# A change to a kernel

A Trainium2 kernel in raw Bass. Each change is traced through the code before it is run; then its result is given, and at the end why.

## The inputs

From the reference program:

~~~python
kernel_name = 'mk_xattn_seq_d4_seqx_r4_e2b37e'
~~~

The reference program's inputs, by name, type and shape:

~~~text
x: float32 [2, 1024, 256]
ctx_1024: float32 [2, 77, 256]
itok_BxS_0_255: int32 [2, 1024]
mask_Bx1x1xS2_if1: int32 [2, 1, 1, 77]
L0_xattn_w_qkv: float32 [256, 768]
L0_xattn_b_qkv: float32 [768]
L0_xattn_w_ckv: float32 [256, 512]
L0_xattn_b_ckv: float32 [512]
L0_xattn_g1: float32 [256]
L0_xattn_be1: float32 [256]
L0_xattn_g2: float32 [256]
L0_xattn_be2: float32 [256]
L0_xattn_gf: float32 [256]
L0_xattn_bf: float32 [256]
L0_xattn_w1: float32 [256, 1024]
L0_xattn_b1: float32 [1024]
L0_xattn_w2: float32 [1024, 256]
L0_xattn_b2: float32 [256]
L1_xattn_Wq: float32 [3, 256, 256]
L1_xattn_bq: float32 [3, 256]
L1_xattn_Wk: float32 [3, 256, 256]
L1_xattn_bk: float32 [3, 256]
L1_xattn_Wv: float32 [3, 256, 256]
L1_xattn_bv: float32 [3, 256]
L1_xattn_gamma: float32 [3, 256]
L1_xattn_beta: float32 [3, 256]
L1_xattn_Wff: float32 [3, 256, 256]
L1_xattn_bff: float32 [3, 256]
L2_xattn_gamma_q: float32 [256]
L2_xattn_gamma_kv: float32 [256]
L2_xattn_Wq: float32 [256, 256]
L2_xattn_Wk: float32 [256, 256]
L2_xattn_Wv: float32 [256, 256]
L2_xattn_Wo: float32 [256, 256]
L3_xattn_wv: float32 [16, 16]
L3_xattn_wk: float32 [16, 16]
L3_xattn_wq: float32 [16, 16]
L3_xattn_w_out: float32 [256, 256]
L3_xattn_b_out: float32 [256]
L3_xattn_g1: float32 [256]
L3_xattn_beta1: float32 [256]
L3_xattn_w_ff1: float32 [256, 1024]
L3_xattn_b_ff1: float32 [1024]
L3_xattn_w_ff2: float32 [1024, 256]
L3_xattn_b_ff2: float32 [256]
L3_xattn_g2: float32 [256]
L3_xattn_beta2: float32 [256]
~~~

## The kernel

This version passes the check below. Parts that the changes do not touch are left out, as marked.

~~~python
from contextlib import ExitStack
import concourse.bass as bass
from concourse import mybir
F32 = mybir.dt.float32
F32R = mybir.dt.float32r
BF16 = mybir.dt.bfloat16
I32 = mybir.dt.int32
ALU = mybir.AluOpType
ACT = mybir.ActivationFunctionType
AX = mybir.AxisListType
ds = bass.ds
B, T, D, F, SC = 2, 1024, 256, 1024, 77
# ... lines 13 to 15 left out
TB = T // P
CH = 512
# ... lines 18 to 20 left out
ROWS_L1 = ["bv0", "bv1", "bv2", "gamma0", "gamma1", "gamma2", "beta0", "beta1", "beta2", "bff0", "bff1", "bff2"]
# ... lines 22 to 30 left out
K_RUNS = [(0, 3), (1, 3), (2, 3)]
# ... lines 32 to 41 left out
        self.step, self.var_ready, self.std_ready, self.scale_ready, self.normed, self.weighted, self.finished = s
# ... lines 43 to 61 left out
class AttentionSems:
    def __init__(self, s):
# ... lines 64 to 68 left out
        self.triangle, self.second_summed = s[25:27]
# ... lines 70 to 94 left out
class ValueItem:
    def __init__(self, mms, p, row, g, dst):
        self.mms, self.p, self.row, self.g, self.dst = mms, p, row, g, dst
class KeyTile:
    def __init__(self, c, kind, j, diag, q0, first, last, index):
        self.c, self.kind, self.j, self.diag, self.q0 = c, kind, j, diag, q0
        self.first, self.last, self.index = first, last, index
# ... lines 102 to 114 left out
def program(nc, ctx, a, out):
    def sb(name, shape, dt=F32):
        return ctx.enter_context(nc.sbuf_tensor(name, shape, dt))
    def lasting(prefix, n):
        return [ctx.enter_context(nc.semaphore(f"{prefix}_{i}")) for i in range(n)]
    sets = [[ctx.enter_context(nc.semaphore(f"set{r}_{i}")) for i in range(SEMAPHORES)] for r in range(3)]
# ... lines 121 to 128 left out
    X = sb("x_res", [P, NT, D])
    Y = sb("y_tok", [P, NT * D])
    XT = sb("x_feat", [P, NT * D])
# ... lines 132 to 134 left out
    RB = sb("rows_odd", [P, len(ROWS_L1), D])
# ... lines 136 to 175 left out
    Y3 = Y[:, :].rearrange("p (t d) -> p t d", d=D)
# ... lines 177 to 195 left out
    def need(e, sem, value):
        if not (isinstance(value, int) and value <= 0):
            e.wait_ge(sem, value)
# ... lines 199 to 206 left out
    def row(R, names, name):
        return R[:, names.index(name), :]
# ... lines 209 to 223 left out
    def load_more(e):
        for w, name in ((W0.w1, "w1"), (W0.w2, "w2")):
            e.dma_start(w, kp(a[name])).then_inc(ld.w1c, 16)
        e.dma_start(RB[:, :, :], a["rows1"].partition_broadcast(P)).then_inc(ld.w1a, 16)
# ... lines 228 to 245 left out
    def load_pool(e):
# ... lines 247 to 257 left out
        for j in range(3):
            e.tensor_scalar(SHIFT[:, j:j + 1], POS[:, 0:1], -1.0, j - 1.0, ALU.mult, ALU.add)
# ... lines 260 to 269 left out
    def four(src3, c, p=P):
        return src3[0:p, 4 * c:4 * c + 4, :]
    def wide(r):
        return r.unsqueeze(1).broadcast_to([P, 4, D])
    def ln_steps(e, s, src, mode, eps, add=None, weighted=None, arrived=None):
        def statistics(c):
            if arrived is not None:
                e.wait_ge(arrived[c], 16)
            if add is not None:
                e.tensor_tensor(four(src, c), four(src, c), four(add, c), ALU.add)
                e.drain()
            for t in range(4 * c, 4 * c + 4):
                e.bn_stats(STATS[:, t, :], src[:, t, :])
            e.drain()
            for t in range(4 * c, 4 * c + 4):
                e.bn_aggr(MV[:, t, :], STATS[:, t, :])
            e.drain()
            v = slice(4 * c, 4 * c + 4)
            mean, var = MV[:, v, 0], MV[:, v, 1]
            if mode == "rms":
                e.tensor_tensor(VE[:, v], mean, mean, ALU.mult)
                e.drain()
                e.scalar_tensor_tensor(VE[:, v], VE[:, v], eps, var, ALU.add, ALU.add).then_inc(s.var_ready, 1)
            elif mode == "unbiased":
                e.tensor_scalar(VE[:, v], var, D / (D - 1.0), None, ALU.mult).then_inc(s.var_ready, 1)
            else:
                e.tensor_scalar(VE[:, v], var, eps, None, ALU.add).then_inc(s.var_ready, 1)
        def scales(c):
            v = slice(4 * c, 4 * c + 4)
            e.wait_ge(s.std_ready, c + 1)
            if mode == "unbiased":
                e.tensor_scalar(SD[:, v], SD[:, v], eps, None, ALU.add)
                e.drain()
            if mode == "rms":
                e.reciprocal(RS[:, v], SD[:, v]).then_inc(s.scale_ready, 1)
                return
            e.reciprocal(RS[:, v], SD[:, v])
            e.drain()
            e.scalar_tensor_tensor(NB[:, v], MV[:, v, 0], -1.0, RS[:, v], ALU.mult, ALU.mult).then_inc(s.scale_ready, 1)
        def add_bias(c):
            e.wait_ge(s.weighted, c + 1)
            e.tensor_tensor(four(weighted[0], c), four(weighted[0], c), wide(weighted[1]), ALU.add).then_inc(s.finished, 1)
        return statistics, scales, add_bias
    def ln_vector(e, s, src, mode, eps, add=None, weighted=None, arrived=None):
        statistics, scales, add_bias = ln_steps(e, s, src, mode, eps, add, weighted, arrived)
        for c in range(NC + 1):
            if c < NC:
                statistics(c)
            if c > 0:
                scales(c - 1)
            if weighted and c > 2:
                add_bias(c - 3)
        if weighted:
            for c in range(NC - 2, NC):
                add_bias(c)
    def ln_gpsimd(e, s, z, g, dst, chunks=range(NC)):
        for c in chunks:
            e.wait_ge(s.normed, c + 1)
            e.tensor_tensor(four(dst, c), four(z, c), wide(g), ALU.mult).then_inc(s.weighted, 1)
    def square_root(e, s, c):
        v = slice(4 * c, 4 * c + 4)
        e.wait_ge(s.var_ready, c + 1)
        e.activation(SD[:, v], VE[:, v], ACT.Sqrt).then_inc(s.std_ready, 1)
    def normalise(e, s, c, src, dst, mode):
# ... lines 334 to 337 left out
        z.then_inc(s.normed, 1)
# ... lines 339 to 435 left out
    def project_scalar(e, s, sections):
        def second(it, i):
# ... lines 438 to 440 left out
        for is_feature, it, i in in_order(sections):
# ... lines 442 to 447 left out
            if last is not None:
                second(*last)
            last = it, i
        second(*last)
    def project_vector(e, s, sections):
# ... lines 453 to 455 left out
        def value(v, i):
# ... lines 457 to 461 left out
            r = v.row[0:v.p, :].rearrange("p (h w) -> p h w", h=16)
# ... lines 463 to 547 left out
    def v_items(b, w, off, rowv, dst, ngroup, tile0):
        its = []
        for t in range(b * TB, (b + 1) * TB):
            mms = [(XTF[:, k, t * P:(t + 1) * P], w[:, k, off:off + D]) for k in range(KT)]
            its.append(ValueItem(mms=[(slice(0, D), mms)], p=P, row=rowv, g=ngroup,
                                       dst=dst[b, :, :, t % TB + tile0, :].rearrange("g p w -> p g w")))
        return its
    def vc_items(w, off, rowv, dst, ngroup, diag=False):
        its = []
        for b in range(B):
            lhs = [CTXT[:, k, b * SC:(b + 1) * SC] for k in range(KT)]
            if diag:
                mms = [(slice(k * P, (k + 1) * P), [(lhs[k], w)]) for k in range(KT)]
            else:
                mms = [(slice(0, D), [(lhs[k], w[:, k, off:off + D]) for k in range(KT)])]
            its.append(ValueItem(mms=mms, p=SC, row=rowv, g=ngroup,
                                       dst=dst[b, :, 0:SC, 0, :].rearrange("g p w -> p g w")))
        return its
    def attention(stage, dh, groups, ctx_keys=False, self_keys=False, causal=False, window=False, scale=1.0,
                  masked=False, query_mask=False, constants_kept=False, norm=None, twice=None):
        A = Attention(dh=dh, n=groups, ctx=ctx_keys, self_keys=self_keys, causal=causal, window=window, scale=scale,
                            masked=masked, query_mask=query_mask)
        A.sums = dh == 64 and self_keys
        A.s = sems(stage, AttentionSems, 27)
        A.nh = 4 if dh == 16 else 2
        A.slots = (3 if self_keys else 7) if dh == 16 else (2 if self_keys else 3)
        A.turn = 3
        A.loop = False
        A.ahead = 1 if self_keys else 2
        A.pairs = A.nh // 2
        A.tiles = []
        for c in range(2):
            n_self = 0 if not self_keys else 4 * (c + 1) if causal else TB
# ... lines 581 to 584 left out
            for i, (kind, j) in enumerate(keys):
                diag = causal and kind == "self" and j >= 4 * c
                A.tiles.append(KeyTile(c=c, kind=kind, j=j, diag=diag, q0=P * (j - 4 * c) if diag else 0,
                                               first=i == 0, last=i == len(keys) - 1, index=len(A.tiles)))
        A.triangles = 0
        for t in A.tiles:
            A.triangles += t.diag
            t.triangle = A.triangles
        A.nt = len(A.tiles)
        A.nt0 = sum(t.c == 0 for t in A.tiles)
        A.steps = A.nt * A.pairs
        A.chunks = []
        if ctx_keys and not window:
            n, size = A.nh * TB, 5 if self_keys else 6
            A.chunks += [("ctx", i, min(size, n - i), 0) for i in range(0, n, size)]
        if self_keys:
            products = [[(i, half)] for i in range(TB) for half in range(2)]
            if causal:
                products = [[(i, 0)] for i in range(3, TB)] + [[(7, 1)], [(0, 0), (2, 0)], [(4, 1), (6, 1)], [(1, 0), (5, 1)]]
            A.chunks += [("self", h, p, 0) for h in range(A.nh) for p in products]
        A.halved = self_keys and dh == 64
        A.norm, A.twice = norm, twice
        A.halves = [[i for i, (kind, h, of, _) in enumerate(A.chunks)
                     if (kind == "ctx" or of[0][0] < TB // 2) == (c == 0)] for c in range(2)]
        A.outs = ("E",) if dh == 16 else ("D", "E")
        A.parts = 3 if dh == 16 else 2
        A.work = [order(A, r) for r in range(-1, A.n + 1)]
        q_loads, kv_loads = (3, 4 * (ctx_keys + self_keys)) if dh == 16 else (3, 4)
        A.loads = q_loads + kv_loads * self_keys
        if dh == 64 and self_keys:
            A.loads = 4
        A.first_loads = (4 if dh == 16 else 7) * (not self_keys) + 4 * (dh == 64 and self_keys)
        A.constants_kept = constants_kept
        A.first_in_front = dh == 64
        return A
    def order(A, r):
# ... lines 621 to 628 left out
        if r == A.n:
            return [[("C", -1, 1)] + [("B", -1, 1)] * A.sums + [(w, -1, 1) for w in A.outs]]
        o = [[] for _ in range(A.nt + 1)]
        late = int(A.sums)
        if r > 0:
            o[0].append(("C", -1, 1))
            if A.sums:
# ... lines 636 to 641 left out
        span = A.nt + 1 if A.ahead == 2 else A.nt - 3
        if r == 0 and A.halved:
            start = A.nt0 - 2
# ... lines 645 to 651 left out
        o[min(A.nt0 + 1, A.nt)].insert(0, ("C", 0, 0))
        if A.sums:
            o[A.nt0 + 2].append(("B", 0, 0))
        o[min(A.nt0 + 2 + late, A.nt)] += [(w, 0, 0) for w in A.outs]
# ... lines 656 to 658 left out
    def numbered(A, i, r):
        def count(k):
            return sum(x[0] not in "CB" for items in A.work[k + 1] for x in items)
        first = sum(count(k) for k in range(-1, r))
        turn = sum(count(k + 1) for k in range(A.turn)) if A.loop else 0
        assert turn % 2 == 0
        n, res = 0, []
        for items in A.work[r + 1]:
            row = []
            for w, dg, k in items:
                row.append((w, dg, k, i * turn + (first + n), 6 + (first + n) % 2))
                n += w not in "CB"
            res.append(row)
# ... lines 672 to 714 left out
    def load_group(e, A, g, u, pieces=(0, 1, 2, 3), cols=slice(0, T)):
        sem = A.s.loaded[u]
        if A.dh == 16:
            q, k = slot16(A, u)
            row = 0
            for piece, ((q0, q1), (k0, k1)) in enumerate(zip(Q_RUNS, K_RUNS)):
                sl = slice(row, row + 16 * (q1 - q0))
                row = sl.stop
# ... lines 723 to 749 left out
    def load_context(e, A, piece):
# ... lines 751 to 755 left out
        elif A.dh == 16:
            k = slot16(A, 0)[1]
            row = sum(16 * (k1 - k0) for k0, k1 in K_RUNS[:piece])
            k0, k1 = K_RUNS[piece]
            e.dma_start(k[row:row + 16 * (k1 - k0), :, 0:SC],
# ... lines 761 to 783 left out
    def send_first_rows(e, A, c):
# ... lines 785 to 789 left out
        for part in range(A.parts):
            for h in range(A.nh):
                rows = slice(TB * h + 4 * c, TB * h + 4 * c + 4)
# ... lines 793 to 798 left out
    def attention_sync(e, A):
        s = A.s
        def load(g):
            if A is at3 and g == A.n // B:
                second_batch_stored(e)
            if g < A.n:
                need(e, s.pv_tile, (g - A.slots + 1) * A.nt)
# ... lines 806 to 843 left out
                qa, qb, ka, kb = (x.bitcast(F32) for x in slot64(A, u))
                fill(e, qb[64:96, :, :], 0.0)
                if A.self or u == 0:
                    if A.ctx:
                        fill(e, ka[:, :, :], 0.0)
                        fill(e, kb[0:64, :, :], 0.0)
                    fill(e, kb[64:96, :, :], 0.0)
                    fill(e, kb[64:66, :, 0:T if A.self else SC], 1.0)
        e.drain().then_inc(s.cleared, 1)
    def attention_gpsimd(e, A):
        s = A.s
# ... lines 855 to 873 stand in the diff
            e.wait_ge(A.s.denominated, 2 * r + t.c - 1)
            e.tensor_copy(total, p).then_inc(A.s.second_summed, 1)
        else:
            e.drain()
            e.tensor_tensor(total, total, p, ALU.add).then_inc(A.s.second_summed, 1)
    def triangle_gpsimd(e, A):
        for g in range(A.n):
            for t in A.tiles:
                for pair in range(A.pairs if t.diag else 0):
                    e.wait_ge(A.s.p_ready, g * A.steps + t.index * A.pairs + pair + 1)
                    p = PB[:, t.index % 2, pair, :, 0:P]
                    e.affine_select(out=p, in_=p, compare_op=ALU.is_ge, fill=0.0, base=0, pattern=[[0, 2], [1, P]],
                                    channel_multiplier=-1).then_inc(A.s.triangle, 1)
    def attention_chunk(e, A, w, dg, k, n, bank, i, r):
        s = A.s
        need(e, s.chunk_free, n - 1)
        if w in "AL":
# ... lines 891 to 896 left out
            if kind == "ctx":
                wide = SC if A.dh == 16 else SC + 1
                for j in range(qt):
                    hj, tj = divmod(h + j, TB)
                    add_mask = A.masked and A.dh == 16
                    o = PS[:, bank, j * 80:j * 80 + wide]
                    m = e.matmul(o, q[0:rows, hj, tj * P:(tj + 1) * P],
                                 keys[0:rows, head_of_k(A, r + dg, hj), 0:wide], start=True, stop=not add_mask, skip_group_check=True)
# ... lines 905 to 908 left out
            else:
                at = 0
                for qt, half in qt:
                    wide = min(CH, (qt + 1) * P - half * CH) if A.causal else CH
                    k0 = half * CH + (P if A.dh == 16 else 0)
                    m = e.matmul(PS[:, bank, at:at + wide], q[0:rows, h, qt * P:(qt + 1) * P],
                                 keys[0:rows, h, k0:k0 + wide], start=True, stop=True, skip_group_check=True)
                    at += wide
        elif w == "M":
            e.wait_ge(s.max_ready, i * A.turn + (r + dg + 1 + A.halved - k))
            m = e.transpose(PS[0:A.nh * TB, bank, 0:P], MX[:, 0:A.nh * TB], ID[:, :])
# ... lines 920 to 926 left out
    def attention_tensor(e, A):
# ... lines 928 to 930 left out
        def scores(t, pair, heads, i, r):
            st = t.index * A.pairs + pair
            if heads[0] == 0:
                need(e, s.gated if A.window else s.p_ready, (i * A.turn + r) * A.steps + (st - 1))
            for hh in heads:
                h, bank = 2 * pair + hh, 2 * (st % 2) + hh
                o = PS[:, bank, 0:CH - t.q0]
                qs = slice(t.c * CH + t.q0, (t.c + 1) * CH)
# ... lines 939 to 944 left out
                else:
                    qa, qb, ka, kb = slot64(A, slot_of(A, r))
                    ks = slice(t.j * P, (t.j + 1) * P)
# ... lines 948 to 950 left out
            if heads[-1] == 1:
                m.then_inc(s.s_ready, 1)
        def with_v(t, i, r):
            if t.diag:
                e.wait_ge(s.triangle, ((i * A.turn + r) * A.triangles + t.triangle) * A.pairs)
            else:
                e.wait_ge(s.p_ready, (i * A.turn + r) * A.steps + (t.index + 1) * A.pairs)
            if t.first:
                need(e, s.copied, (i * A.turn + r - 1) * 2 + (t.c + 1) if A.dh == 16 else (i * A.turn + r) * 2 + t.c)
            bank = 4 + t.c if A.dh == 16 else 4
            w = P // A.nh
            vt = t.j + (1 if t.kind == "self" and A.dh == 16 else 0)
            V = slot_v(A, r, slot_of(A, r))[:, vt * P:(vt + 1) * P].rearrange("p (h w) -> p h w", h=A.nh)
            for h in range(A.nh):
                m = e.matmul(PS[w * h:w * (h + 1), bank, t.q0:CH], V[:, h, :],
                             PB[:, t.index % 2, h // 2, h % 2, 0:CH - t.q0], start=t.first, stop=t.last,
                             skip_group_check=True)
# ... lines 968 to 975 stand in the diff
                             skip_group_check=True)
            m.then_inc(s.denominated, 1)
        def run(i, r):
            work = numbered(A, i, r)
            if A.window and 0 <= r < A.n:
                e.wait_ge(s.loaded[slot_of(A, r)], loaded_value(A, i, r))
            if r == A.n and A.sums:
                denominators(r - 1, 1)
            if r == -1 and A.first_in_front:
                return
            if r in (-1, A.n):
# ... lines 987 to 996 left out
            for idx in range(A.nt + 1):
                if A.sums and (idx == A.nt0 + 2 or (idx == 2 and r > 0)):
                    denominators(r - (idx == 2), int(idx == 2))
                pieces = []
                if A.halved and r == 0 and idx == A.nt0:
                    e.wait_ge(s.first_rows, 2 * 16 * A.parts * A.nh)
                if idx < A.nt and A.dh == 64:
                    pieces += [(scores, A.tiles[idx], 0, (h,)) for h in range(2)]
                elif idx < A.nt:
                    pieces += [(scores, A.tiles[idx], k, (0, 1)) for k in range(A.pairs)]
                if idx > 0:
                    pieces += [(with_v, A.tiles[idx - 1])]
                chunks = [x for x in work[idx] if x[0] not in "CB"]
# ... lines 1010 to 1014 left out
                        chunk(*x, i, r)
                    done = upto
        each_step(A, e, run)
    def norm_scalar(e, nm, idx):
        if idx == 6:
            for c in range(NC // B):
                square_root(e, nm, c)
        if idx > 7:
            t = idx - 8
            e.wait_ge(nm.scale_ready, t // 4 + 1)
            z = e.activation(Y3[:, t, :], X[:, t, :], ACT.Identity, scale=RS[:, t:t + 1], bias=NB[:, t:t + 1])
# ... lines 1026 to 1045 stand in the diff
                square_root(e, n2, c)
        if 6 <= idx < 10:
            normalise_pair(e, n2, (idx - 6) // 2, idx % 2, X, Y3)
    def twice_vector(e, n2, nf, idx):
        if idx in (1, 3):
            e.drain()
            attention_moments(e, n2, idx // 2)
        if idx == 5:
            for c in range(NC // B):
                scaling(e, n2, c)
        if idx in (9, 11):
            c = idx // 2 - 4
            e.wait_ge(n2.normed, 2 * c + 2)
            e.tensor_tensor(four(Y3, c), four(Y3, c), wide(row(RA, ROWS_L0, "g2")), ALU.mult).then_inc(n2.weighted, 2)
            second_moments(e, n2, c)
            variance(e, nf, c)
    def attention_scalar(e, A):
        s = A.s
        def run(i, r):
            if r in (-1, A.n):
                return
            g = i * A.turn + r
            for t in A.tiles:
                for pair in range(A.pairs):
                    st = t.index * A.pairs + pair
                    e.wait_ge(s.gated if A.window else s.s_ready, g * A.steps + (st + 1))
# ... lines 1072 to 1079 stand in the diff
                    else:
                        bias = 0.0
                        if A.masked:
                            b = g // (A.n // B)
                            col = b if t.kind == "ctx" else b * TB + t.j
                            bias = KB[:, col:col + 1]
                        e.activation(dst, PS[:, 2 * (st % 2):2 * (st % 2) + 2, 0:CH - t.q0], ACT.Exp, scale=A.scale,
                                     bias=bias).then_inc(s.p_ready, 1)
                if A.norm is not None and r == A.n // B:
                    norm_scalar(e, A.norm[0], t.index)
                if A.twice is not None and r == A.n - 1:
                    twice_scalar(e, A.twice[0], t.index)
        each_step(A, e, run)
    def maximum_part(e, A, i, n, bank, g, scratches, last):
        s = A.s
        maxp = MXP[:, 0:A.nh * TB * 3].rearrange("p (h t s) -> p h t s", h=A.nh, t=TB)
        maxf = MXP[:, 0:A.nh * TB * 3].rearrange("p (h s) -> p h s", s=3)
# ... lines 1097 to 1114 left out
        else:
            at = 0
            for qt, half in qt:
                wide = min(CH, (qt + 1) * P - half * CH)
                if qt // 4 == half:
                    m = e.tensor_tensor_reduce(CAUSAL_SCR[i % 2][:, at:at + wide], PS[:, bank, at:at + wide],
                                               CAUSAL[:, CH - wide:CH], 1.0, LOWEST, ALU.add, ALU.max,
                                               maxp[:, h, qt, half:half + 1])
                else:
                    m = e.tensor_reduce(maxp[:, h, qt, half:half + 1], PS[:, bank, at:at + wide], AX.X, ALU.max)
                at += wide
            m.then_inc(s.chunk_free, 1)
        if last:
            e.drain()
            e.tensor_reduce(MX[:, 0:A.nh * TB].rearrange("p (h t) -> p h t", h=A.nh), maxp, AX.X, ALU.max)\
                .then_inc(s.max_ready, 1)
    def maximum_split(e, A, v, bank):
        s = A.s
        w = A.nh * TB
        mt = MT[0:w, :]
        p1 = MP[0:w, v, 0, :] if A.dh == 16 else MPR[0:w, v, 0, :]
        e.tensor_scalar(p1, PS[0:w, bank, 0:P], -1.0, None, ALU.mult)
        e.tensor_scalar(mt, PS[0:w, bank, 0:P], -1.0, None, ALU.mult).then_inc(s.chunk_free, 1)
# ... lines 1138 to 1147 left out
    def attention_vector(e, A):
# ... lines 1149 to 1152 left out
        def gate(t, r, g):
            st = t.index * A.pairs + r
            e.wait_ge(s.s_ready, g * A.steps + (st + 1))
            need(e, s.pv_tile, g * A.nt + (t.index - 1))
            win = MB[:, ds(g // (A.n // B) * T + t.c * CH, CH)].unsqueeze(1).broadcast_to([P, 2, CH])
            e.scalar_tensor_tensor(PB[:, t.index % 2, r, :, :], PS[:, 2 * (st % 2):2 * (st % 2) + 2, :], 0.0, win,
                                   ALU.max, ALU.mult).then_inc(s.gated, 1)
# ... lines 1160 to 1163 left out
        def reciprocal(den, g, c):
# ... lines 1165 to 1170 left out
            if A.query_mask:
                t0 = g // (A.n // B) * TB + 4 * c
                e.drain()
                r = e.tensor_tensor(rc, rc, QM[:, t0:t0 + 4].unsqueeze(2).broadcast_to([P, 4, A.nh]), ALU.mult)
            return r
        def output(w, n, bank, g, c):
# ... lines 1177 to 1189 left out
            e.tensor_tensor(dst, o[:, :, :, 0:A.dh], rc, ALU.mult).then_inc(s.chunk_free, 1)
        def run(i, r):
# ... lines 1192 to 1199 left out
            for idx, items in enumerate(numbered(A, i, r)):
                if A.window and r not in (-1, A.n) and idx < A.nt:
                    for pair in range(A.pairs):
                        gate(A.tiles[idx], pair, g)
                for w, dg, k, n, bank in items:
                    if w == "C":
                        last = A.nt0 if k == 0 else A.nt
                        e.wait_ge(s.pv_tile, (g + dg) * A.nt + last)
                        e.tensor_copy(OT[:, :], PS[:, 4 + k if A.dh == 16 else 4, :]).then_inc(s.copied, 1)
                        continue
                    if w == "B":
                        e.wait_ge(s.denominated, 2 * (g + dg) + k + 1)
                        e.tensor_copy(OD[:, :], PS[0:64, 5, :]).then_inc(s.denominators_copied, 1)
                        continue
                    e.wait_ge(s.chunk_ready, n + 1)
                    if w in "AL":
                        part_of_max(k, n, bank, g + dg, w == "L")
                    elif w == "M":
                        if A.halved and (r, dg) == (0, 0):
                            e.wait_ge(s.first_rows, 16 * A.parts * A.nh)
# ... lines 1220 to 1227 stand in the diff
                    twice_vector(e, *A.twice, idx)
        each_step(A, e, run)
    HID = [SCR[:, :], OT[:, :]]
    W_H, W_L = (STK1[:, 4096 * i:4096 * (i + 1)] for i in range(2))
    XH, XL = (STK1[:, 8192 + 2048 * i:8192 + 2048 * (i + 1)].rearrange("p (s k n) -> p s k n", s=2, k=KT) for i in range(2))
    HID_H, HID_L = (STK1[:, 12288 + 2048 * i:12288 + 2048 * (i + 1)].rearrange("p (s n) -> p s n", s=4) for i in range(2))
    MT_F = F // P
    def split_high(e, s, w, half):
        for i in range(4 * half, 4 * half + 4):
            a = slice(CH * i, CH * (i + 1))
            h = e.activation(W_H[:, a], w[:, a], ACT.Copy)
        h.then_inc(s.w_high, 1)
    def split_low(e, s, w, half):
        e.wait_ge(s.w_high, half + 1)
        for i in range(4 * half, 4 * half + 4):
            a = slice(CH * i, CH * (i + 1))
# ... lines 1244 to 1253 left out
    def ffn_tensor(e, s, sp, between):
        w1h, w1l = (w[:, 0:2048].rearrange("p (k n) -> p k n", k=KT) for w in (W_H, W_L))
        w2h, w2l = (w[:, 2048:4096].rearrange("p (m n) -> p m n", m=MT_F) for w in (W_H, W_L))
        def hidden(i):
            c, m = divmod(i, MT_F)
# ... lines 1259 to 1263 left out
            ms = slice(m * P, (m + 1) * P)
# ... lines 1265 to 1269 left out
        def second(i):
            c, m = divmod(i, MT_F)
# ... lines 1272 to 1276 left out
            for t in range(4):
                o = PS[:, 4 + 2 * (c % 2) + t // 2, t % 2 * D:(t % 2 + 1) * D]
                ts = slice(t * P, (t + 1) * P)
# ... lines 1280 to 1284 left out
        for i in range(n + 3):
            if i < n:
                hidden(i)
                between(*divmod(i, MT_F))
            if i >= 3:
                second(i - 3)
    def ffn_scalar(e, s, func, col, between):
        for i in range(NC * MT_F):
# ... lines 1293 to 1299 left out
            between(*divmod(i, MT_F))
    def ffn_vector(e, s, between):
        for i in range(NC * MT_F):
# ... lines 1303 to 1305 left out
            between(*divmod(i, MT_F))
# ... lines 1307 to 1312 left out
    def add_row_to(e, c, r):
        e.tensor_tensor(four(X, c), four(X, c), wide(r), ALU.add)
# ... lines 1315 to 1329 left out
    def variance(e, s, c):
# ... lines 1331 to 1333 left out
        v = slice(4 * c, 4 * c + 4)
        e.tensor_scalar(VE[:, v], MV[:, v, 1], 1e-5, None, ALU.add).then_inc(s.var_ready, 1)
    def scaling(e, s, c):
        v = slice(4 * c, 4 * c + 4)
# ... lines 1338 to 1340 left out
        e.scalar_tensor_tensor(NB[:, v], MV[:, v, 0], -1.0, RS[:, v], ALU.mult, ALU.mult).then_inc(s.scale_ready, 1)
    def normalise_pair(e, s, c, h, src, dst):
# ... lines 1343 to 1345 left out
        z.then_inc(s.normed, 1)
    def gain_pair(e, s, c, h, g, dst):
        e.wait_ge(s.normed, 2 * c + h + 1)
        v = slice(4 * c + 2 * h, 4 * c + 2 * h + 2)
        e.tensor_tensor(dst[:, v, :], Y3[:, v, :], g.unsqueeze(1).broadcast_to([P, 2, D]), ALU.mult).then_inc(s.weighted, 1)
    def bias_added(e, s, c, dst, r):
        e.wait_ge(s.weighted, 2 * c + 2)
        e.tensor_tensor(four(dst, c), four(dst, c), wide(r), ALU.add).then_inc(s.finished, 1)
    def first_ffn_tensor(e, s, sp, cs, nf, tn):
        def turn_one(c, k):
            e.wait_ge(nf.normed, 2 * c + 2)
            turn_alone(e, tn, c, k, 3, KT * c + k, Y3)
# ... lines 1358 to 1366 left out
    def first_ffn_scalar(e, s, sp, cs, n2, nf, tn):
# ... lines 1368 to 1372 left out
        for h in range(2):
            normalise_pair(e, nf, 0, h, Y3, Y3)
# ... lines 1375 to 1380 left out
        def between(c, m):
            if m == 1 and 0 < c < NC - 1:
                square_root(e, nf, c + 1)
            if m in (0, 4) and c + 2 < NC:
                normalise_pair(e, n2, c + 2, m // 4, X, Y3)
            if m in (2, 3) and c + 1 < NC:
                normalise_pair(e, nf, c + 1, m - 2, Y3, Y3)
# ... lines 1388 to 1391 left out
    def attention_moments(e, n2, c):
        e.tensor_tensor(four(X, c), four(X, c), four(Y3, c), ALU.add)
# ... lines 1394 to 1396 left out
    def second_moments(e, n2, c):
        bias_added(e, n2, c, Y3, row(RA, ROWS_L0, "be2"))
        e.drain()
        moments(e, c, Y3)
    def first_ffn_vector(e, s, sp, zs, n2, nf):
        b2 = row(RA, ROWS_L0, "b2")
# ... lines 1403 to 1406 left out
        for i in range(4, 8):
            a = slice(CH * i, CH * (i + 1))
# ... lines 1409 to 1434 left out
    def first_ffn_gpsimd(e, sp, cs, zs, n2):
        g2 = row(RA, ROWS_L0, "g2")
# ... lines 1437 to 1439 left out
        for c in range(B, NC):
            for h in range(2):
                gain_pair(e, n2, c, h, g2, Y3)
        zeros_gpsimd(e, zs)
    def last_ffn_tensor(e, s, sp, to, sq, nm, tz):
        def turn_z(c, k):
            e.wait_ge(nm.normed, 2 * c + 2)
            turn_alone(e, tz, c, k, 3, KT * c + k, Y3)
        def turn_out(c):
            for k in range(KT):
                turn_alone(e, to, c, k, k, KT * c + k - 1, Y3)
# ... lines 1451 to 1476 left out
    def last_ffn_scalar(e, s, sp, to, sq, nm, tz, last):
# ... lines 1478 to 1484 left out
        square_root(e, nm, 0)
        take_out(2)
        for h in range(2):
            normalise_pair(e, nm, 0, h, X, Y3)
# ... lines 1489 to 1494 left out
        for c in range(1, NC):
            square_root(e, nm, c)
        def between(c, m):
            if m in (0, 1) and c + 1 < NC:
                e.wait_ge(sq.product2, 2 * c + 4)
                normalise_pair(e, nm, c + 1, m, X, Y3)
# ... lines 1501 to 1505 left out
            if m == 7 and c > 0:
                normalise_pair(e, last, c - 1, 0, X, Y3)
            if m == 2 and c > 1:
                normalise_pair(e, last, c - 2, 1, X, Y3)
        ffn_scalar(e, s, ACT.Relu, COLS["L3f"], between)
        normalise_pair(e, last, NC - 2, 1, X, Y3)
        square_root(e, last, NC - 1)
        for h in range(2):
            normalise_pair(e, last, NC - 1, h, X, Y3)
    def last_ffn_vector(e, s, sq, nm, last):
        def projected(c):
# ... lines 1517 to 1523 left out
            variance(e, nm, c)
        def rows_added(c):
            bias_added(e, nm, c, X, r3("beta1"))
# ... lines 1527 to 1534 left out
        scaling(e, nm, 0)
# ... lines 1536 to 1540 left out
        for c in range(1, NC):
            scaling(e, nm, c)
        rows_added(0)
        def between(c, m):
# ... lines 1545 to 1555 left out
            if m == 2 and c + 1 < NC:
                bias_added(e, nm, c + 1, X, r3("beta1"))
# ... lines 1558 to 1570 left out
    def last_ffn_gpsimd(e, sp, nm, last):
        split_low(e, sp, W3_FF, 0)
        for h in range(2):
            gain_pair(e, nm, 0, h, r3("g1"), X)
        split_low(e, sp, W3_FF, 1)
        for c in range(NC):
            if c + 1 < NC:
                for h in range(2):
                    gain_pair(e, nm, c + 1, h, r3("g1"), X)
# ... lines 1580 to 1595 left out
    def last_norm_vector(e, nm, sq, near):
        statistics, scales, add_bias = ln_steps(e, nm, X, "unbiased", 1e-8, add=Y3,
                                                weighted=(X, row(RB, ROWS_L1, "beta2")))
        for c in range(NC):
            if c < 2:
                statistics(c + 2)
            else:
                add_bias(c)
# ... lines 1604 to 1606 left out
            square_vector(e, sq, row(RB, ROWS_L1, "bff2"), (2 * c, 2 * c + 1))
            if c < 2:
                scales(c + 2)
            if c == 0:
                near_scale_vector(e, near)
    def square_vector(e, s, leaky, pairs_of_tiles):
        for j in pairs_of_tiles:
# ... lines 1614 to 1620 left out
            e.scalar_tensor_tensor(z, y, 0.2, y, ALU.mult, ALU.max)
# ... lines 1622 to 1644 left out
    def context_tensor(e, s):
# ... lines 1646 to 1651 left out
        ones, bias = ONES_ROW[0:1, 0:KROWS], row(RB, ROWS_L1, "bv0")
        for b in range(B):
            for j in range(3):
                cols = slice(64 * j, 64 * j + P)
# ... lines 1656 to 1661 left out
    def context_keys_scalar(e, s):
        e.wait_ge(s.key_product, 1)
        for m in range(KT):
            for h in range(2):
                rows = slice(64 * h, 64 * h + 64)
# ... lines 1667 to 1687 left out
    def zeros_gpsimd(e, s):
        e.wait_ge(s.zeros_found, 1)
        for b in range(B):
            e.tensor_scalar(DM[0:SC, b, :].rearrange("p (h n) -> p h n", h=4),
                            IDB[0:SC, 0:SC].unsqueeze(1).broadcast_to([SC, 4, SC]), KZ[0:SC, b:b + 1], NEG1 * 8,
                            ALU.mult, ALU.mult)
    FIRST_PASS = 25
    def first_pass(A, t):
        if t < FIRST_PASS:
            return []
        items = [x for row in numbered(A, 0, -1) for x in row]
        n, steps = t - FIRST_PASS, LSTEPS - FIRST_PASS
        return items[n * len(items) // steps:(n + 1) * len(items) // steps]
    def layer_numbers(front):
        turns, features, values = {}, {}, {}
        def add(table, key, use=True):
# ... lines 1704 to 1708 left out
        for t in range(LSTEPS):
            c, i = divmod(t, 4)
# ... lines 1711 to 1728 left out
    def layer_tensor(e, s, nm, l, front, items, A):
# ... lines 1730 to 1758 left out
        def value(c, j):
# ... lines 1760 to 1762 left out
            (_, mms), = items.values[c][j].mms
# ... lines 1764 to 1776 left out
        def scores(t):
            c, j = divmod(t, 4)
# ... lines 1779 to 1792 left out
        def with_values(t):
            e.wait_ge(s.p_taken, t + 1)
            need(e, s.added, t)
            for j in range(3):
                m = e.matmul(PS[:, 7, 64 * j:64 * j + P], PTURN[0:KROWS, t % 2, j, :], VB[0:KROWS, t // TB, j, :],
# ... lines 1798 to 1803 left out
        for t in range(0 if front else 4, LSTEPS):
            c, i = divmod(t, 4)
# ... lines 1806 to 1813 left out
            if i == 2 and not front and ok(-1):
                e.wait_ge(nm.normed, c)
                turn("y", c - 1, Y3)
# ... lines 1817 to 1839 left out
            if i == 2 and front and ok(-1):
                e.wait_ge(nm.normed, c)
                turn("y", c - 1, Y3)
# ... lines 1843 to 1847 left out
    def layer_scalar(e, s, nm, l, front):
# ... lines 1849 to 1891 left out
        for t in range(0 if front else 4, LSTEPS):
            c, i = divmod(t, 4)
# ... lines 1894 to 1898 left out
            if i == 2 and not front and ok(-1):
                take("y", c - 1, (COLS["gamma"] + 2 * l, COLS["beta"] + 2 * l))
            if not front and t in (6, 14):
                square_root(e, nm, t // 8 + 2)
# ... lines 1903 to 1908 left out
            if i == 1 and front and ok(norm):
                square_root(e, nm, c + norm)
            if i == 1 and front and ok(1):
                take("x", c + 1)
            if ok(norm) and (i == 1 if front else i == 3 and c > 1):
                normalise(e, nm, c + norm, X, Y3, "unbiased")
# ... lines 1915 to 1920 left out
            if i == 2 and front and ok(-1):
                take("y", c - 1, (COLS["gamma"] + 2 * l, COLS["beta"] + 2 * l))
    def layer_vector(e, s, nm, l, front, items, A):
        turns, features, values = layer_numbers(front)
        norm = -1 if front else 0
        statistics, scales, add_bias = ln_steps(e, nm, X, "unbiased", 1e-8, add=None if front else Y3,
                                                weighted=(X, row(RB, ROWS_L1, f"beta{l}")))
        den, rec = RC[:, 0:4], RC[:, 4:8]
        weight = lambda t: RC[:, 8 + 4 * (t % 2):12 + 4 * (t % 2)]
        def query_sums(c):
            e.tensor_reduce(KSUM[:, 4 * c:4 * c + 4], four(X, c), AX.X, ALU.add)
# ... lines 1932 to 1941 left out
        def total(t):
# ... lines 1943 to 1948 left out
            e.tensor_scalar(weight(t), rec, QM[:, t:t + 1], None, ALU.mult).then_inc(s.summed, 1)
# ... lines 1950 to 1952 left out
        def leaky(c, p):
            n = values["ff", c, p]
            t = 4 * c + 2 * p
            y, x = Y3[:, t:t + 2, :], X[:, t:t + 2, :]
            e.wait_ge(s.v_product, n + 1)
            e.tensor_tensor(y, value_bank(front, n).rearrange("p (t d) -> p t d", t=2),
                            row(RB, ROWS_L1, f"bff{l}").unsqueeze(1).broadcast_to([P, 2, D]), ALU.add).then_inc(s.v_taken, 1)
            e.drain()
            e.scalar_tensor_tensor(y, y, 0.2, y, ALU.mult, ALU.max)
            e.drain()
            e.tensor_tensor(x, x, y, ALU.add).then_inc(s.encoded, 1)
        def keys(c):
            v = slice(4 * c, 4 * c + 4)
            e.drain()
            e.tensor_reduce(KSUM[:, v], four(X, c), AX.X, ALU.add)
# ... lines 1968 to 1971 left out
            e.tensor_scalar(KB[:, v], KZ[:, v], NEG1, None, ALU.mult)
# ... lines 1973 to 1977 left out
        def value(c, j):
# ... lines 1979 to 1982 left out
            e.tensor_tensor(LVAL[i % 4], value_bank(front, n)[:, 0:D], items.values[c][j].row, ALU.add).then_inc(s.v_taken, 1)
# ... lines 1984 to 1996 left out
        for t in range(0 if front else 4, LSTEPS):
            c, i = divmod(t, 4)
# ... lines 1999 to 2009 left out
            if i == 1 and front and ok(norm):
                statistics(c + norm)
            if not front and t in (5, 13):
                statistics(t // 8 + 2)
# ... lines 2014 to 2019 left out
            if ok(norm) and (i == 1 if front else i == 2 and c > 1):
                scales(c + norm)
# ... lines 2022 to 2038 left out
    def layer_gpsimd(e, s, nm, l, front, A):
        turns, features, values = layer_numbers(front)
        norm = -1 if front else 0
        def weigh(t):
# ... lines 2043 to 2045 left out
            e.tensor_tensor(p, p, w, ALU.mult).then_inc(s.weighed, 1)
# ... lines 2047 to 2064 left out
        for t in range(0 if front else 4, LSTEPS):
# ... lines 2066 to 2078 left out
            for n in weighed_now:
                e.wait_ge(nm.normed, n + 1)
                e.tensor_tensor(four(X, n), four(Y3, n), wide(row(RB, ROWS_L1, f"gamma{l}")), ALU.mult).then_inc(nm.weighted, 1)
# ... lines 2082 to 2133 left out
    def near_context_gpsimd(e, s):
        e.wait_ge(ld.w3, 16 * W3_LOADS)
        e.tensor_tensor(CTXG[0:SC], CTXN[0:SC, :, :], gkv[0:SC, :].unsqueeze(1).broadcast_to([SC, B, D]), ALU.mult).then_inc(s.ctx_weighted, 1)
# ... lines 2137 to 2404 left out
    def window_vector(e, s, z):
# ... lines 2406 to 2443 left out
        def weigh(u):
# ... lines 2445 to 2455 left out
            e.tensor_tensor(WN[:, u % 2].rearrange("p (t j h) -> p t j h", t=2, j=NEAR), w,
                            DEN.unsqueeze(2).broadcast_to([P, 2, NEAR, 16]), ALU.mult).then_inc(s.weighed, 1)
# ... lines 2458 to 2588 left out
    def _(e):
# ... lines 2590 to 2615 left out
        e.dma_start(IDX, a["idx"].rearrange("b t -> (b t)").partition_broadcast(P)).then_inc(ld.masks, 16)
# ... lines 2617 to 2624 left out
        for c in range(NC):
            e.wait_ge(ln3o.finished, c + 1)
# ... lines 2627 to 2629 left out
    def _(e):
# ... lines 2631 to 2660 left out
    def _(e):
# ... lines 2662 to 2688 left out
    def _(e):
# ... lines 2690 to 2732 left out
    def _(e):
# ... lines 2734 to 2795 left out
~~~

## The check

Each version is built for the chip and then run in the instruction-level simulator with its race detector on. The run must end, and the outputs must be finite and agree with the reference within bounds. A version can fail by a data race, a semaphore race, a deadlock, NaN or inf, wrong values, a read of memory that it has not written, or a refusal by the build. The simulator fills memory that was never written with NaN and refuses most reads of bytes that still belong to an earlier tile. The race detector takes semaphore waits and drains, with what follows from them, as order. Queue order serves between TensorE's matmuls and transposes, except in the row-tile case below; on another engine it does not order a compute instruction's write after an earlier compute instruction's read, whatever the distance. It also counts as data races, when nothing orders them, two engines on one PSUM bank and 32-partition quadrant, reads included; two matmuls from different row tiles of one tiling mode into one bank and quadrant; and two Pool instructions in which different Q7 cores both read or both write the same 16 partitions, the cores being counted from each operand's start partition. A wait on an engine's compute instruction covers its earlier compute instructions. Most reads of SBUF or PSUM bytes last written under another tensor's name are refused, padding included.

## Change 1, to the kernel above

~~~diff
--- before.py
+++ after.py
@@ -855,19 +855,24 @@
         for r in range(A.n if A.sums else 0):
             for t in A.tiles:
                 e.wait_ge(s.p_ready, r * A.steps + t.index + 1)
-                heads = slice(0, 1 if r == A.n - 1 else 2)
+                heads = slice(0, 1 if shared(A, r, t.index) else 2)
                 p, total = PB[:, t.index % 2, 0, heads, :], PSUMS[:, t.c, heads, :]
                 if t.first:
                     if r > 0:
                         e.wait_ge(s.denominated, 2 * r + t.c - 1)
                     e.tensor_scalar(total, p, 1.0, None, ALU.mult)
                 else:
+                    if not shared(A, r, t.index) and shared(A, r, t.index - 1):
+                        e.wait_ge(s.second_summed, shared_upto(A, r * A.nt + t.index))
                     e.tensor_tensor(total, total, p, ALU.add)
                 e.drain().then_inc(s.tile_summed, 1)
                 if t.last:
                     e.sem_inc(s.summed, 1)
-    def second_head_vector(e, A, t):
-        r = A.n - 1
+    def shared(A, r, idx):
+        return r == A.n - 1 or (r == 1 and idx < 5)
+    def shared_upto(A, n):
+        return sum(shared(A, *divmod(k, A.nt)) for k in range(n))
+    def second_head_vector(e, A, r, t):
         e.wait_ge(A.s.p_ready, r * A.steps + t.index + 1)
         p, total = PB[:, t.index % 2, 0, 1, :], PSUMS[:, t.c, 1, :]
         if t.first:
@@ -968,8 +973,7 @@
             m.then_inc(s.pv_tile, 1)
         def denominators(g, c):
             e.wait_ge(s.summed, 2 * g + c + 1)
-            if g == A.n - 1:
-                e.wait_ge(s.second_summed, (c + 1) * A.nt0)
+            need(e, s.second_summed, shared_upto(A, g * A.nt + (c + 1) * A.nt0))
             need(e, s.denominators_copied, 2 * g + c)
             for h in range(2):
                 m = e.matmul(PS[32 * h:32 * (h + 1), 5, :], ONES[:, :], PSUMS[:, c, h, :], start=True, stop=True,
@@ -1026,20 +1030,24 @@
             if t % 4 == 3:
                 z.then_inc(nm.normed, 1)
     def norm_vector(e, nm, l, r, idx):
-        statistics, scales, add_bias = ln_steps(e, nm, X, "unbiased", 1e-8, add=Y3,
-                                                weighted=(X, row(RB, ROWS_L1, f"beta{l}")))
+        statistics, scales, _ = ln_steps(e, nm, X, "unbiased", 1e-8, add=Y3)
         if r == 0 and idx in (1, 4):
             e.drain()
             statistics(idx // 4)
         if r == 0 and idx == 7:
             for c in range(NC // B):
                 scales(c)
-        if r == 1 and idx in (1, 4):
-            c = idx // 4
-            e.wait_ge(nm.normed, c + 1)
-            e.tensor_tensor(four(X, c), four(Y3, c), wide(row(RB, ROWS_L1, f"gamma{l}")), ALU.mult).then_inc(nm.weighted, 1)
-            e.drain()
-            add_bias(c)
+        if r == 1 and idx < TB * 2:
+            t, second = divmod(idx, 2)
+            x = X[:, t, :]
+            e.wait_ge(nm.normed, t // 4 + 1)
+            if second:
+                e.drain()
+                m = e.tensor_tensor(x, x, row(RB, ROWS_L1, f"beta{l}"), ALU.add)
+            else:
+                m = e.tensor_tensor(x, Y3[:, t, :], row(RB, ROWS_L1, f"gamma{l}"), ALU.mult)
+            if t % 4 == 3:
+                m.then_inc(nm.finished if second else nm.weighted, 1)
     def twice_scalar(e, n2, idx):
         if idx == 5:
             for c in range(NC // B):
@@ -1072,8 +1080,7 @@
                     need(e, s.pv_tile, g * A.nt + (t.index - 1))
                     if A.sums:
                         need(e, s.tile_summed, g * A.nt + (t.index - 1))
-                        if r == A.n - 1:
-                            need(e, s.second_summed, t.index - 1)
+                        need(e, s.second_summed, shared_upto(A, g * A.nt + (t.index - 1)))
                     dst = PB[:, t.index % 2, pair, :, 0:CH - t.q0]
                     if A.window:
                         e.activation(dst, dst, ACT.Square, scale=A.scale).then_inc(s.p_ready, 1)
@@ -1220,8 +1227,8 @@
                         split_max((r + dg) % 3, bank)
                     else:
                         output(w, n, bank, g + dg, k)
-                if A.sums and r == A.n - 1 and idx < A.nt:
-                    second_head_vector(e, A, A.tiles[idx])
+                if A.sums and idx < A.nt and shared(A, r, idx):
+                    second_head_vector(e, A, r, A.tiles[idx])
                 if A.norm is not None and r >= A.n // B:
                     norm_vector(e, *A.norm, r - A.n // B, idx)
                 if A.twice is not None and r == A.n - 1:
~~~

### Trace

1. Hunks in order.
 - Pool sum loop: the head slice, and a new `second_summed` wait before adding into `PSUMS[:, t.c, heads, :]`.
 - New `shared` and `shared_upto`; `second_head_vector` takes `r`.
 - `denominators`: its `second_summed` wait becomes unconditional through `need`.
 - `norm_vector`: group `r == 1` of the second batch is split by tile over 16 steps; touches X, Y3, `nm.weighted`, `nm.finished`.
 - `attention_scalar`: the `second_summed` wait guarding PB now applies to every group.
 - `attention_vector`: the second head is also summed for r = 1, idx 0 to 4.

2. Sizes. For dh 64, `A.nh` is 2 and `A.pairs` is 1, so `A.steps` equals `A.nt`. Non-causal self keys give `n_self = TB = 8` per c. With no other tiles, nt = 16 and nt0 = 8. The passing `norm_scalar` handles `t = idx - 8` and signals at t = 3 and 7; the old vector waited for `normed` 2, so idx must reach 15. More than 16 tiles would run into the second batch's tiles. Hence nt = 16 wherever norm applies. D = 256 gives four heads, two per group, and two batches: A.n = 4.

3. Counts of `shared_upto(A, n)`. For n up to 16 it is 0; n = 17 gives 1; n = 21 gives 5; it stays 5 to n = 48; n = 56 gives 13; n = 64 gives 21. Vector increments once per shared tile in both branches: five at r = 1 and sixteen at r = 3, total 21. Every value is reachable, and all increments come from one queue in order. `range(-1)` is empty, and `need` skips 0.

4. Does Pool add head 1 too early at r = 1? Tiles 0 to 4: Pool uses heads 0:1 and Vector uses head 1, so the bytes are disjoint. Tile 5: `not shared(1,5)` and `shared(1,4)` hold, so Pool waits for `shared_upto(21) = 5`, which is Vector's tile 4 add. Its own head 0 was drained after tile 4. Tiles 6 and 7 follow Pool drains. Tile 8 is `t.first` for c = 1 and waits for `denominated` 2. At r = 2 tile 0 the first branch is taken, with `denominated` 3 behind it; that is denominators(1,0), which itself waited for 5. No Pool write to head 1 is loose.

5. Does Vector overwrite head 1 too early at r = 1 tile 0? It waits `denominated >= 2*1+0-1 = 1`. That increment is on the matmul reading `PSUMS[:, 0]`, issued after `summed >= 1`, which Pool raised after its drain. So Pool's r = 0 writes and TensorE's read are both ordered before. Tiles 1 to 4 take the `e.drain()` branch, which gives the read-after-write that the Trainium skill's VectorE page says queue order does not give. At r = 3 tile 0 needs 5 and tile 8 needs 6, namely denominators(2,0) and (2,1); the latter is issued on TensorE at r = 3 idx 2, before tile 8.

6. PB reuse. Scalar writes slot `idx % 2` after `second_summed >= shared_upto(g*16 + idx - 1)`. At g = 1 idx 2, n = 17 gives 1, so Vector has read tile 0. At idx 6, n = 21 gives 5, so tile 4 has been read. At idx 7 it is 5, and tile 5 is Pool's, covered by `tile_summed`. At g = 2 idx 0, 5 is already met. At g = 3 idx 2, n = 49 gives 6, tile 0 of that group. All readers are covered.

7. TensorE reads. denominators(0,c) needs 0; (1,0) has n = 24 giving 5; (1,1) gives 5; (3,0) gives 13; (3,1) gives 21. Head 1 tiles 5 to 7 of group 1 are Pool's, covered by `summed`. Values match the writers.

8. Can the new work in r = 1 form a cycle? Vector now does maximum items for the next group, then the tile sum. At step idx its items need chunks from TensorE step idx. TensorE there needs at most `p_ready` of tile idx-1. Scalar's exp of tile idx-1 needs Vector's sum of tile idx-3, in an earlier Vector step. Pool's tile 5 needs Vector tile 4, which needs only `p_ready` of tile 4; that exp needs `tile_summed` through tile 2. Denominators at TensorE idx 2 of r = 1 need `summed` 2, all from r = 0. Vector tile 0 needs denominators(0,0), issued at r = 0 idx 10. Every edge points backward. Lines 636 to 641, which place the earlier group's "B", are left out; the old r = 3 pass ran those alongside second-head sums, and denominators(0,1) depends on nothing that Vector does in r = 1 after tile 0.

9. `norm_vector`, second part. `r == 1` is attention group 3. The loop covers idx 0 to 16, so idx 0 to 15 gives t = 0 to 7, twice each. idx 0: waits `normed` 1, X[0] = Y3[0]*gamma. idx 1: drain, X[0] += beta. idx 6: X[3] product, `weighted` becomes 1. idx 7: drain, add, `finished` 1. idx 14: `weighted` 2; idx 15: drain, `finished` 2. Totals are as before. A `finished` wait covers earlier Vector instructions of the chunk. Scalar's read of X and write of Y3 happened in group 2 and are ordered by `normed`. The earlier bn_stats reads of X are followed by the drains in `statistics`.

10. Removed wait: `add_bias` waited for `nm.weighted`. Could a later `weighted >= 3` in the layer be met by mixed increments, Pool's two and only one of Vector's? The increment at idx 14 is completed by the drain at idx 15, before any later Vector wait, and Pool's products wait on `normed` 3, which comes afterwards. No semaphore race appears.

11. Does anything need X of batch 0 before idx 15? `finished` now arrives up to eleven steps later. No printed attention line waits on it; consumers in the following stage may only wait longer. The attention stage's Vector output for group 2 and later belongs to batch 1, so Y3 tiles 0 to 7 are not overwritten. A next-stage Vector read of X[7] would follow the output work of r = 4; the opening lines of that stage are left out.

12. Operands: X[:, t, :] , Y3[:, t, :] and the RB row are all [128, 256] SBUF fp32 from partition 0. `ln_steps` with `weighted=None` only builds closures, and the unused third is never called. `second_head_vector` has one printed call, with the new signature.

13. Weighing. No printed line leaves a fault. The riskiest new access is Pool's tile 5 add over head 1 at r = 1, closed by `e.wait_ge(s.second_summed, shared_upto(A, r * A.nt + t.index))`. What remains is a hidden consumer or an undrained read of X after idx 15. The forecast is a pass.

Verdict before the run: it passes the check (chance of passing: 87 in 100).

### Result

The version passed the check. It also gave the right result on a Trainium2 chip.

## Why change 1 passed

A near version failed with a data race:

~~~text
RaceCondition: Single-core race (core 0)
READ(x_feat) without proper synchronization with prior op WRITE(x_feat) which is DVE instruction #1454, but this READ is only synchronized with DVE instructions through #1453.
Prior Instruction I-15294 : DVE TensorTensor out=[dt.float32@x_feat_set+1536:[[4096, 128], [1, 512]]] in=[dt.float32@x_feat_set+1536:[[4096, 128], [1, 512]], dt.float32@x_feat_set+512:[[4096, 128], [1, 512]]] op=AluOpType.add  update:S[set0_26]++1
[cut]
~~~

From that version to this one:

~~~diff
--- before.py
+++ after.py
@@ -863,4 +863,6 @@
                     e.tensor_scalar(total, p, 1.0, None, ALU.mult)
                 else:
+                    if not shared(A, r, t.index) and shared(A, r, t.index - 1):
+                        e.wait_ge(s.second_summed, shared_upto(A, r * A.nt + t.index))
                     e.tensor_tensor(total, total, p, ALU.add)
                 e.drain().then_inc(s.tile_summed, 1)
~~~

The easiest place to break is the handover of head 1 inside group 1. `shared` gives tiles 0 to 4 of `r == 1` to VectorE, in `second_head_vector`. From tile 5 Pool takes `slice(0, 2)` and runs `e.tensor_tensor(total, total, p, ALU.add)` over both heads, so it reads and rewrites the head 1 sum that VectorE last wrote. Pool's wait on `p_ready` and its own drains say nothing about that VectorE add. The wait on `second_summed` for `shared_upto(A, r * A.nt + t.index)` does: with 16 tiles per group it is `shared_upto(21)` = 5, the increment of VectorE's tile 4 add.

The near version lacks only that `if` and its wait. Its message names a DVE add on `x_feat` that updates `set0_26`. `second_summed` is the last of `s[25:27]`, index 26, so the add comes from `second_head_vector`. The unsynchronised read is one instruction short of it, #1453 against #1454. The cut message does not print the reader; it is likely Pool's tile 5 add. The deciding rule comes from the code and the check: engines are ordered only by a wait that covers the producing instruction. The skill's architecture page likewise says that engines synchronise only through semaphores.

The trace in hindsight. The forecast was right. Step 4 decided it: it found tile 5 as the switch and closed it with the wait for 5, the very line the near version lacks. The recounts hold: 0, 1, 5, 13 and 21 for `shared_upto` at 16, 17, 21, 56 and 64; Scalar's value 6 at n = 49; `finished` reaching 2 at idx 15. The pass settles, for the check, the doubts left in steps 8 and 11, which touched left-out lines: where the earlier group's "B" stands, and whether the next stage reads X too early. The chip run gave the right result too.

To carry over. When a change splits a running sum between two engines for only some tiles, find the first tile where one engine takes the sum back and check that it waits for the other engine's last add, with the semaphore count worked out at that tile.
